# A change to a kernel

A Trainium2 kernel in raw Bass. Each change is traced through the code before it is run; then its result is given, and at the end why.

## The inputs

From the reference program:

~~~python
kernel_name = 'mk_flamingo_gated_d1_seqx_r4_d4e787'
~~~

The reference program's inputs, by name, type and shape:

~~~text
x: float32 [4, 512, 512]
ctx_512: float32 [4, 64, 128]
g_xattn: float32 [1]
g_ffn: float32 [1]
L0_xattn_Wq: float32 [512, 512]
L0_xattn_Wkv_expand: float32 [1024, 128]
L0_xattn_Wout: float32 [512, 512]
L0_ffn_gate_w: float32 [8, 512]
L0_ffn_w1: float32 [8, 256, 512]
L0_ffn_w2: float32 [8, 512, 256]
L0_ffn_w3: float32 [8, 256, 512]
L0_ffn_ws1: float32 [256, 512]
L0_ffn_ws2: float32 [512, 256]
L0_ffn_ws3: float32 [256, 512]
~~~

## The kernel

This version passes the check below. Parts that the changes do not touch are left out, as marked.

~~~python
from contextlib import ExitStack
import numpy as np
import concourse.bass as bass
import concourse.mybir as mybir
F32 = mybir.dt.float32
F16 = mybir.dt.float16
I32 = mybir.dt.int32
ALU = mybir.AluOpType
ACT = mybir.ActivationFunctionType
AX = mybir.AxisListType
PE_ENGINE = mybir.EngineType.PE
SP_ENGINE = mybir.EngineType.SP
# ... lines 13 to 15 left out
SK, L = 64, 128
NH, HD = 16, 32
E, INTER = 8, 256
TOK = B * SQ
NT = TOK // P
PER = SQ // P
# ... lines 22 to 31 left out
BLOCKS = LIST // P
# ... lines 33 to 48 left out
def block_program(nc, x, ctx_rows, gates, wq, wkv, wout, gate_w, experts, out):
    with ExitStack() as stack:
# ... lines 51 to 73 left out
        S = part(PER * NH * SK)
# ... lines 75 to 136 left out
        earlier = sb("earlier", [P, P], F16)
# ... lines 138 to 163 left out
        bank = [stack.enter_context(nc.psum_tensor(f"bank{n}", [P, 512], F32)) for n in range(8)]
        score_bank, turn_bank, mm_bank = bank[0:2], bank[2:4], bank[4:8]
# ... lines 166 to 193 left out
        own_step, sent_step, spot_step, row_hot, hots, sends, ld_listed, got0_hi, got0_step, lists_mm, got_ready = (
            sem(n) for n in ("own_step", "sent_step", "spot_step", "row_hot", "hots", "sends", "ld_listed", "got0_hi", "got0_step",
                             "lists_mm", "got_ready"))
# ... lines 197 to 199 left out
        z_mm, base_ready = sem("z_mm"), sem("base_ready")
# ... lines 201 to 267 left out
        def down_bank(f, i):
            if f < B - 2:
                return mm_bank[2 + i % 2]
            return (score_bank[1], mm_bank[2], mm_bank[3], mm_bank[2])[i] if f == B - 2 else mm_bank[3 - i % 2]
        def out_bank(b, i):
            return mm_bank[ATTEND_LAST[i] if isinstance(b, int) and b == B - 1 else i]
# ... lines 274 to 418 left out
        def _(pool):
# ... lines 420 to 427 left out
            pool.affine_select(out=ident[:, :], in_=ident[:, :], compare_op=ALU.not_equal, fill=1.0,
                               base=0, pattern=[[-1, P]], channel_multiplier=1).then_inc(consts, 1)
            pool.affine_select(out=earlier[:, :], in_=earlier[:, :], compare_op=ALU.is_gt, fill=0.0,
                               base=0, pattern=[[1, P]], channel_multiplier=-1).then_inc(consts, 1)
            pool.memset(kbd.bitcast(F32), 0.0).then_inc(consts, 1)
            pool.iota(first_high[:, :], pattern=[[-1, E]], base=E, channel_multiplier=0,
                      allow_small_or_imprecise_dtypes=True).then_inc(consts, 1)
            pool.iota(list_at[:, :], pattern=[[LIST, E]], base=0, channel_multiplier=0,
                      allow_small_or_imprecise_dtypes=True).then_inc(consts, 1)
            pool.iota(seen[:, :], pattern=[[LIST, E]], base=0, channel_multiplier=0,
                      allow_small_or_imprecise_dtypes=True).then_inc(consts, 1)
            pool.affine_select(out=before_e[:, :], in_=before_e[:, :], compare_op=ALU.is_ge, fill=0.0,
                               base=-BLOCKS, pattern=[[-BLOCKS, E]], channel_multiplier=1).then_inc(consts, 1)
            pool.affine_select(out=upto_e[:, :], in_=upto_e[:, :], compare_op=ALU.is_ge, fill=0.0,
                               base=0, pattern=[[-BLOCKS, E]], channel_multiplier=1).then_inc(consts, 1)
            pool.affine_select(out=not_last[:, :], in_=not_last[:, :], compare_op=ALU.is_gt, fill=0.0,
                               base=(E - 1) * BLOCKS, pattern=[[0, 1]], channel_multiplier=-1).then_inc(consts, 1)
            for n in range(2):
                pool.iota(pair[:, n, :, :, 0], pattern=[[P, PER], [0, 2]], base=(n - 2) * SQ - TOK,
                          channel_multiplier=1).then_inc(consts, 1)
            pool.iota(token[:, :], pattern=[[P, PER]], base=(B - 1) * SQ - TOK, channel_multiplier=1,
                      allow_small_or_imprecise_dtypes=True).then_inc(consts, 1)
            pool.iota(along[:, :], pattern=[[1, P]], base=0, channel_multiplier=0,
                      allow_small_or_imprecise_dtypes=True).then_inc(consts, 1)
            pool.iota(down_no[:, :], pattern=[[0, 1]], base=0, channel_multiplier=1,
                      allow_small_or_imprecise_dtypes=True).then_inc(consts, 1)
            pool.iota(spare_at[:, :], pattern=[[P, TILES]], base=0, channel_multiplier=1,
                      allow_small_or_imprecise_dtypes=True).then_inc(consts, 1)
            pool.iota(tile_no[:, :], pattern=[[1, TILES]], base=0, channel_multiplier=0,
# ... lines 457 to 479 left out
            def softmax_mask(b):
# ... lines 481 to 483 left out
                pool.affine_select(out=sv, in_=sv, compare_op=ALU.is_ge, fill=FILL, base=0,
# ... lines 485 to 586 left out
        def _(act):
            def hi(dst, src, scale=1.0):
                return nc.scalar.activation(dst, src, ACT.Copy, scale=scale)
            def fill_k(b):
                for n in range(GH):
                    rows = slice(n * HD, (n + 1) * HD)
                    last = hi(kbdv[rows, :, :, n % 2 * SK:(n % 2 + 1) * SK],
                              kc[rows, :, :, bass.ds(b, 1), :].rearrange("p h g b k -> p h g (b k)"))
                    last.then_inc(k_filled, 1)
# ... lines 596 to 615 left out
            def values_hi(b):
                act.wait_ge(v_mm, b + 1)
                hi(vc[:, 0, b, :], mm_bank[b][:, :], S_KV / (S_CTX * S_W)).then_inc(v_hi, 1)
# ... lines 619 to 631 left out
            def tanh_h(b, i):
                act.wait_ge(h_mm, 4 * b + i + 1)
                nc.scalar.activation(th[:, i % 2, :], mm_bank[i % 2][:, 0:INTER], ACT.Tanh,
# ... lines 635 to 668 left out
            def send_lists(g0, g1):
                act.wait_ge(sent_step, 3)
                for g in range(g0, g1):
# ... lines 672 to 711 left out
            def last_attention(b, f):
# ... lines 713 to 727 left out
                for n, g in enumerate(ATTEND_LAST):
                    act.wait_ge(a_mm, 4 * b + n + 1)
                    hi(aTv[:, 0, g, :], mm_bank[g][:, :], S_A / (S_P * S_KV)).then_inc(a_hi, 1)
# ... lines 731 to 756 left out
            def iteration(b, prev):
# ... lines 758 to 782 left out
                for g in range(NG):
                    act.wait_ge(a_mm, 4 * b + g + 1)
                    hi(aTv[:, 0, g, :], mm_bank[g][:, :], S_A / (S_P * S_KV)).then_inc(a_hi, 1)
# ... lines 786 to 804 left out
            def project_hi(b, g):
                act.wait_ge(q_mm, 4 * b + g + 1)
                hi(qTv[:, 0, g, :], mm_bank[g][:, :], S_Q / (S_LN * S_W)).then_inc(q_hi, 1)
# ... lines 808 to 898 left out
        def _(dve):
# ... lines 900 to 978 left out
            def values_lo(b):
                dve.wait_ge(v_hi, b + 1)
                lo(vc[:, 1, b, :], mm_bank[b][:, :], vc[:, 0, b, :], S_KV / (S_CTX * S_W)).then_inc(v_lo, 1)
            def turn_lo(b, kind, i):
                number, bank_ = turn_no(b, kind, i)
                dve.wait_ge(turned_hi, number)
                turn_halves(lambda dst, src, scale: lo(dst[1], src, dst[0], scale), kind, i, bank_).then_inc(turned_lo, 1)
# ... lines 986 to 1003 left out
            lg_bank = mm_bank[3][:, 0:PER * E].rearrange("p (i e) -> p i e", i=PER)
# ... lines 1005 to 1062 left out
            def hidden(b, i):
# ... lines 1064 to 1066 left out
                V.scalar_tensor_tensor(out=uu[:, s, :], in0=th[:, s, :], scalar=1.0, in1=mm_bank[s][:, 0:INTER],
                                       op0=ALU.add, op1=ALU.mult).then_inc(u_ready, 1)
                dve.wait_ge(u_ready, t + 1)
                V.scalar_tensor_tensor(out=gg[:, i, :], in0=uu[:, s, :], scalar=0.5 * S_G / (S_LN * S_W) ** 2,
                                       in1=mm_bank[s][:, INTER:2 * INTER], op0=ALU.mult,
                                       op1=ALU.mult).then_inc(g_ready, 1)
            def base(b, i):
                t = 4 * b + i
                dve.wait_ge(z_mm, t + 1)
                V.scalar_tensor_tensor(out=x_tile(t), in0=down_bank(b, i)[:, :], scalar=gl[:, 1:2],
                                       in1=x_tile(t), op0=ALU.mult, op1=ALU.add).then_inc(base_ready, 1)
# ... lines 1078 to 1082 left out
            def after_attention(f):
# ... lines 1084 to 1086 left out
                turn_lo(c, "x2", 1)
                norm2(f, 1)
            def feed_forward(f):
# ... lines 1090 to 1093 left out
                turn_lo(c, "x2", 2)
                hidden(f, 1)
                turn_lo(c, "x2", 3)
                turn_lo(c, "g", 0)
# ... lines 1098 to 1100 left out
                turn_lo(c, "x", 0)
                turn_lo(c, "g", 1)
                router_logits(f)
                base(f, 0)
                router_choose(f, 0)
                turn_lo(c, "x", 1)
                hidden(f, 3)
                turn_lo(c, "g", 2)
                router_choose(f, 1)
                turn_lo(c, "x", 2)
                turn_lo(c, "g", 3)
                base(f, 1)
                turn_lo(c, "x", 3)
                base(f, 2)
                base(f, 3)
            def last_attention(b, f):
# ... lines 1117 to 1119 left out
                turn_lo(b, "x2", 2)
                head_sum(b, 0)
                turn_lo(b, "x2", 3)
# ... lines 1123 to 1125 left out
                turn_lo(b, "g", 0)
# ... lines 1127 to 1132 left out
                for n, g in enumerate(ATTEND_LAST):
                    dve.wait_ge(a_hi, 4 * b + n + 1)
                    lo(aTv[:, 1, g, :], mm_bank[g][:, :], aTv[:, 0, g, :], S_A / (S_P * S_KV)).then_inc(a_lo, 1)
                turn_lo(b, "g", 1)
# ... lines 1137 to 1144 left out
                turn_lo(b + 1, "x2", 0)
                aggregate2(b, 1)
                turn_lo(b + 1, "x2", 1)
# ... lines 1148 to 1156 left out
            def last_place(b):
# ... lines 1158 to 1170 left out
                dve.wait_ge(pos_out, b + 1)
                V.tensor_tensor(tiles_e[:, 0, :], seen[:, :], list_at[:, :], ALU.subtract).then_inc(pick_step, 1)
                for k in range(2):
                    dve.wait_ge(route2_step, chosen - 1 + k)
                    last = step(V.tensor_reduce(last_slot[:, k, :], sel[:, k], AX.X, ALU.add))
                dve.wait_ge(pick_step, 1)
                V.tensor_scalar(tiles_i[:, 0, :], tiles_e[:, 0, :], float(P - 1), float(P), ALU.add,
                                ALU.max).then_inc(pick_step, 1)
                dve.wait_ge(route2_step, last)
                V.tensor_scalar(spot_i[:, 0, :], both(last_slot[:, :, :]), 7, None, ALU.arith_shift_right).then_inc(spot_step, 1)
                V.tensor_scalar(spot_i[:, 1, :], both(last_slot[:, :, :]), P - 1, None, ALU.bitwise_and).then_inc(spot_step, 1)
                dve.wait_ge(pick_step, 2)
                V.tensor_scalar(tiles_i[:, 1, :], tiles_i[:, 0, :], 7, None, ALU.arith_shift_right).then_inc(pick_step, 1)
                dve.wait_ge(spot_step, 2)
                V.tensor_copy(spot[:, :, :], spot_i[:, :, :]).then_inc(spot_step, 1)
                dve.wait_ge(pick_step, 3)
                V.tensor_copy(tiles_e[:, 1, :], tiles_i[:, 1, :]).then_inc(pick_step, 1)
            def rows_hot():
                dve.wait_ge(spot_step, 3)
                dve.wait_ge(img_lo, PARTS * len(IMAGE))
                for g in range(2 * PER):
                    V.tensor_scalar(in_row[:, g, :], along16[:, :], spot[:, 1, g:g + 1], None,
                                    ALU.is_equal).then_inc(row_hot, 1)
            def blocks_hot():
                for g in range(2 * PER):
                    V.tensor_scalar(send[:, 0, g, :], along16[:, :], spot[:, 1, g:g + 1], token[:, g % PER:g % PER + 1],
                                    ALU.is_equal, ALU.mult).then_inc(hots, 1)
                    V.tensor_scalar(in_block[:, g, :], along16[:, :], spot[:, 0, g:g + 1], None,
                                    ALU.is_equal).then_inc(hots, 1)
            def pick_tiles():
                dve.wait_ge(pick_step, 4)
                V.tensor_tensor(tiles_e[:, 2, :], tiles_e[:, 1, :], before_e[:, :], ALU.mult).then_inc(pick_step, 1)
                V.tensor_tensor(tiles_e[:, 3, :], tiles_e[:, 1, :], upto_e[:, :], ALU.mult).then_inc(pick_step, 1)
                dve.wait_ge(pick_step, 6)
                V.tensor_reduce(starts[:, 0:2], tiles_e[:, 2:4, :], AX.X, ALU.add).then_inc(pick_step, 1)
                dve.wait_ge(pick_step, 7)
                V.tensor_tensor(starts[:, 2:3], starts[:, 0:1], own[:, 1:2], ALU.add).then_inc(pick_step, 1)
                V.tensor_scalar(past[:, :], tile_no[:, :], starts[:, 1:2], 1.0 / BLOCKS, ALU.is_ge,
                                ALU.mult).then_inc(pick_ready, 1)
                V.scalar_tensor_tensor(out=order16[:, :], in0=starts[:, 1:2], scalar=not_last[:, :], in1=starts[:, 0:1],
                                       op0=ALU.mult, op1=ALU.subtract).then_inc(pick_ready, 1)
                dve.wait_ge(pick_step, 8)
                V.tensor_scalar(pick[:, :], tile_no[:, :], starts[:, 2:3], None, ALU.is_equal).then_inc(pick_ready, 1)
            def listed_before():
                dve.wait_ge(ld_listed, 16)
                V.tensor_copy(got0[:, 0, :], listed[:, :, 0]).then_inc(got0_step, 1)
                dve.wait_ge(got0_hi, 1)
                V.scalar_tensor_tensor(out=got0[:, 2, :], in0=listed[:, :, 1].bitcast(F32), scalar=S_SEND,
                                       in1=got0[:, 1, :], op0=ALU.mult, op1=ALU.subtract).then_inc(got0_step, 1)
            def add_lists():
                dve.wait_ge(got0_step, 2)
                dve.wait_ge(lists_mm, 1)
                V.tensor_tensor(got[:, :, :], score_bank[1][:, 0:3 * P].rearrange("p (v r) -> p v r", v=3), got0[:, :, :],
                                ALU.add).then_inc(got_ready, 1)
            def column(v):
                return score_bank[0][:, v * TILES:(v + 1) * TILES]
            def read_entries():
                dve.wait_ge(entry_mm, 1)
                V.tensor_scalar(entry[:, 0, :], column(0), float(TOK), None, ALU.add).then_inc(entry_ready, 1)
            def read_table():
                V.tensor_copy(tab[0:1, 0, :], score_bank[0][0:1, 3 * TILES:4 * TILES]).then_inc(table_ready, 1)
                V.tensor_scalar(tab[0:1, 1, :], score_bank[0][0:1, 4 * TILES:5 * TILES], 1.0, None,
                                ALU.add).then_inc(table_ready, 1)
            def read_weights():
                V.tensor_copy(found[:, 0, :], column(2)).then_inc(entry_step, 1)
                V.scalar_tensor_tensor(out=found[:, 1, :], in0=column(0), scalar=0.0, in1=spare_at[:, :],
                                       op0=ALU.is_ge, op1=ALU.mult).then_inc(entry_step, 1)
                dve.wait_ge(entry_step, 1)
                V.scalar_tensor_tensor(out=found[:, 2, :], in0=column(1), scalar=1.0, in1=found[:, 0, :],
                                       op0=ALU.mult, op1=ALU.add).then_inc(entry_step, 1)
                dve.wait_ge(entry_step, 2)
                V.scalar_tensor_tensor(out=entry[:, 1, :], in0=column(0), scalar=float(TOK), in1=found[:, 1, :],
                                       op0=ALU.add, op1=ALU.add).then_inc(weight_ready, 1)
                dve.wait_ge(entry_step, 3)
                V.tensor_scalar(weight[:, :], found[:, 2, :], gl[:, 1:2], 1.0 / S_SEND, ALU.mult,
                                ALU.mult).then_inc(weight_ready, 1)
            def last_feed_forward(f):
                c = f + 1
                norm2(f, 1)
                base(f - 1, 0)
# ... lines 1251 to 1258 stand in the diff
                last_place(f)
                hidden(f, 1)
                rows_hot()
# ... lines 1262 to 1273 stand in the diff
                base(f - 1, 3)
                read_weights()
                turn_lo(c, "g", 2)
                hidden(f, 3)
                base(f, 0)
                turn_lo(c, "g", 3)
                base(f, 1)
            def shared_lo_half(h):
                at = E * WE + h * (HALF // 2)
                dve.wait_ge(shared_hi, h + 1)
                lo(arena16[:, at + HALF:at + HALF + HALF // 2], shared_raw[h],
                   arena16[:, at:at + HALF // 2], S_W).then_inc(shared_lo, 1)
            def probabilities_lo(b, i):
                turn_lo(b, "p", 2 * i)
                turn_lo(b, "p", 2 * i + 1)
            def project_lo(b, g):
                dve.wait_ge(q_hi, 4 * b + g + 1)
                lo(qTv[:, 1, g, :], mm_bank[g][:, :], qTv[:, 0, g, :], S_Q / (S_LN * S_W)).then_inc(q_lo, 1)
            def iteration(b, prev):
                if prev is None:
                    head_max(b, 3)
                    head_sum(b, 0)
                else:
                    feed_forward(prev)
                    router_place(prev)
                    head_sum(b, 2)
                for kind, n in mix(b):
                    if kind == "q":
                        project_lo(b + 1, n)
                        if prev is None and n < 2:
                            head_sum(b, n + 1)
                    elif kind == "v":
                        values_lo(n)
                        if n == 0:
                            head_sum(b, 3)
                    else:
                        probabilities_lo(b, n)
                        if prev is not None and n == 0:
                            head_sum(b, 3)
                        if prev is None:
                            statistics1(((11, 12), (13,), (14,), (15,))[n])
                if prev is None:
                    aggregate1(3)
                for g in range(NG):
                    dve.wait_ge(a_hi, 4 * b + g + 1)
                    lo(aTv[:, 1, g, :], mm_bank[g][:, :], aTv[:, 0, g, :], S_A / (S_P * S_KV)).then_inc(a_lo, 1)
                if prev is None:
                    shared_lo_half(0)
                    shared_lo_half(1)
                    dve.wait_ge(gate_hi, 1)
                    lo(gate_s[:, 1].rearrange("p c e -> p (c e)"), gate_raw[:, :],
                       gate_s[:, 0].rearrange("p c e -> p (c e)"), S_W).then_inc(gate_lo, 1)
                head_max(b + 1, 0)
                x1_and_statistics(b, 0)
                if prev is None:
                    bias1(3)
                head_max(b + 1, 1)
                x1_and_statistics(b, 1)
                aggregate2(b, 0)
                norm2(b, 0)
                x1_and_statistics(b, 2)
                turn_lo(b + 1, "x2", 0)
                head_max(b + 1, 2)
                make_x1(b, 3)
            turn_lo(None, "x", 0)
            turn_lo(None, "x", 1)
            wq_low(0)
            turn_lo(None, "x", 2)
            turn_lo(None, "x", 3)
            wq_low(1)
            dve.wait_ge(ld_x1, 16)
            statistics1(range(PER, PER + 2))
            context_lo()
            project_lo(0, 0)
            statistics1(range(PER + 2, 2 * PER))
            aggregate1(2)
            project_lo(0, 1)
            bias1(2)
            keys_lo()
            dve.wait_ge(wout_hi, 1)
# ... lines 1354 to 1362 left out
            turn_lo(0, "x", 0)
            turn_lo(0, "x", 1)
            statistics1(range(10, 11))
            turn_lo(0, "x", 2)
            turn_lo(0, "x", 3)
# ... lines 1368 to 1399 left out
            base(B - 1, 2)
# ... lines 1401 to 1404 left out
            base(B - 1, 3)
# ... lines 1406 to 1410 left out
                    step(it, s)
            for s in range(RING):
                step(ROUNDS - 1, s, turn=s == 0, nxt=s < 2)
        @block.tensor
        def _(pe):
            def product(dst, pairs):
                steps = [(a(u), b(v)) for a, b in pairs for u, v in ((0, 0), (0, 1), (1, 0))]
                for n, (a, b) in enumerate(steps):
                    last = nc.tensor.matmul(dst, a, b, start=n == 0, stop=n == len(steps) - 1)
                return last
            def turn(dst, src, n):
                for c in range(n):
                    last = nc.tensor.transpose(dst[:, c * P:(c + 1) * P], src[:, c * P:(c + 1) * P], ident[:, :])
                return last
            def keys():
                pe.wait_ge(kv_lo, 2)
                for g in range(NG):
                    product(keys_bank(g).rearrange("p (b k) -> p b k", b=B),
                            [(lambda h, g=g: wkv_s[:, h, g * P:(g + 1) * P],
                              lambda h: ctx_s[:, h, :, 0, :])]).then_inc(k_mm, 1)
            def values(b):
                pe.wait_ge(q_lo, NG + b + 1)
                product(mm_bank[b][:, :],
                        [(lambda h, b=b: ctx_s[:, h, b].rearrange("p e k -> p (e k)"),
                          lambda h: wkv_s[:, h, D:2 * D])]).then_inc(v_mm, 1)
            def router(i0, i1):
                for i in range(i0, i1):
                    cols = mm_bank[3][:, i * E:(i + 1) * E]
                    last = product(cols, [(lambda h, c=c, i=i: x2T[:, h, c, i * P:(i + 1) * P],
                                           lambda h, c=c: gate_s[:, h, c, :]) for c in range(DC)])
                return last
            def shared_w(h, c):
                at = E * WE + h * HALF + c * D
                return arena16[:, at:at + D]
            def turn_tile(b, kind, i):
                number, bank_ = turn_no(b, kind, i)
                if turn_after(b, kind, i) > 0:
                    pe.wait_ge(turned_lo, turn_after(b, kind, i))
                elif b is not None:
                    pe.wait_ge(s_copied, 2 * NT)
                src = {"x": xn1, "x2": xn2, "p": S, "g": gg[:, i % PER, :]}[kind]
                n = IC if kind == "g" else DC
                if kind != "g":
                    src = src[:, i * D:(i + 1) * D]
                turn(bank_, src, n).then_inc(turned, 1)
            def split_done(b, kind, i):
                pe.wait_ge(turned_lo, turn_no(b, kind, i)[0])
            def hidden(f, i):
                split_done(f + 1, "x2", i)
                if i >= 2:
                    pe.wait_ge(g_ready, 4 * f + i - 1)
                product(mm_bank[i % 2][:, :], [(lambda h, c=c: x2T[:, h, c, i * P:(i + 1) * P],
                                                lambda h, c=c: shared_w(h, c)) for c in range(DC)]).then_inc(h_mm, 1)
            def turn_g(f, i):
                pe.wait_ge(g_ready, 4 * f + i + 1)
                turn_tile(f + 1, "g", i)
            def down(f, i):
                split_done(f + 1, "g", i)
                if f < B - 2:
                    if i == 1:
                        pe.wait_ge(lg_out, f + 1)
                    if i >= 2:
                        pe.wait_ge(base_ready, 4 * f + i - 1)
                elif (f, i) == (B - 2, 2):
                    pe.wait_ge(lg_out, B)
                elif f == B - 1 or i == 3:
                    pe.wait_ge(base_ready, 4 * f + i - 1)
                product(down_bank(f, i)[:, :], [(lambda h, c=c: gT[:, i, h, c, :],
                                                    lambda h, c=c: shared_w(h, DC + c))
                                                   for c in range(IC)]).then_inc(z_mm, 1)
            def count_pairs(f):
                pe.wait_ge(mask_ready, f + 1)
                if not isinstance(f, int) or f < B - 1:
                    pe.wait_ge(s_copied, 8 * f + 16)
                dst = score_bank[0]
                nc.tensor.matmul(dst[:, 0:PER * E], earlier[:, :], mask16[:, :], start=True, stop=False)
                for i in range(1, PER):
                    nc.tensor.matmul(dst[:, i * E:PER * E], ones16[:, :], mask16[:, 0:(PER - i) * E],
                                     start=False, stop=i == PER - 1)
                for i in range(PER):
# ... lines 1491 to 1504 stand in the diff
                pe.wait_ge(pick_ready, 3)
                nc.tensor.matmul(score_bank[0][0:1, column(3)], ones16[:, 0:1], past[:, :], start=True, stop=True)
                nc.tensor.matmul(score_bank[0][0:1, column(4)], order16[:, :], past[:, :], start=True, stop=True)
                pe.wait_ge(got_ready, 1)
                for v in range(3):
                    last = nc.tensor.matmul(score_bank[0][:, column(v)], got[:, v, :], pick[:, :],
                                            start=True, stop=True)
                last.then_inc(entry_mm, 1)
            def turn_x(b, i):
                pe.wait_ge(xn1_ready, (0 if b is None else 4 * b + 4) + i + 1)
                turn_tile(b, "x", i)
            def turn_x2(f, i):
                pe.wait_ge(xn2_ready, 4 * f + i + 1)
                turn_tile(f + 1, "x2", i)
            def scores(b, i):
                if not (isinstance(b, int) and b == 0 and i == 0):
                    pe.wait_ge(s_copied, 2 * (4 * b + i))
                for g in range(NG):
                    for n, (u, v) in enumerate(((0, 0), (0, 1), (1, 0))):
                        for half in range(2):
                            at = slice(half * P // 2, (half + 1) * P // 2)
                            ins = nc.tensor.matmul(score_bank[half][:, g * P:(g + 1) * P],
                                                   qTv[at, u, g, i * P:(i + 1) * P], kbdv[at, v, g, :],
                                                   start=n == 0, stop=n == 2)
                            if g == NG - 1 and n == 2:
                                ins.then_inc(s_mm, 1)
            def attend(b, g):
                for n, (u, v) in enumerate(((0, 0), (0, 1), (1, 0))):
                    for j in range(GH):
                        keys_at = slice(j % 2 * SK, (j % 2 + 1) * SK)
                        head = (g * GH + j) * HD
                        last = nc.tensor.matmul(mm_bank[g][j * HD:(j + 1) * HD, :],
                                                vc[keys_at, u, b, head:head + HD], PTv[keys_at, v, pair_of(g, j), :],
                                                start=n == 0, stop=n == 2)
                return last
            def project_out(b, i, order):
                for n, g in enumerate(order):
                    if i == 0:
                        pe.wait_ge(a_lo, 4 * b + n + 1)
                    for u, v in ((0, 0), (0, 1), (1, 0)):
                        last = nc.tensor.matmul(out_bank(b, i)[:, :], aTv[:, u, g, i * P:(i + 1) * P], woutv[:, v, g, :],
                                                start=n == 0 and u + v == 0, stop=n == NG - 1 and u == 1)
                last.then_inc(y_mm, 1)
            def project(b, g):
                product(mm_bank[g][:, :], [(lambda h, c=c: wqv[:, h, g, c, :],
                                            lambda h, c=c: xTv[:, h, c, :]) for c in range(DC)]).then_inc(q_mm, 1)
            def turn_probabilities(b, i):
                pe.wait_ge(p_ready, 4 * b + i + 1)
                turn_tile(b, "p", 2 * i)
                turn_tile(b, "p", 2 * i + 1)
            def feed_forward(f):
                c = f + 1
                turn_x2(f, 1)
                hidden(f, 0)
                scores(c, 3)
                turn_x2(f, 2)
                hidden(f, 1)
                turn_x2(f, 3)
                turn_g(f, 0)
                router(0, 2)
                hidden(f, 2)
                split_done(c, "x2", 3)
                router(2, 4).then_inc(lg_mm, 1)
                turn_x(c, 0)
                turn_g(f, 1)
                down(f, 0)
                hidden(f, 3)
                turn_x(c, 1)
                turn_g(f, 2)
                down(f, 1)
                turn_x(c, 2)
                turn_g(f, 3)
                down(f, 2)
                turn_x(c, 3)
                count_pairs(f)
                down(f, 3)
            def last_attention(b, f):
                turn_x2(f, 1)
                hidden(f, 0)
                scores(b, 3)
                turn_x2(f, 2)
                hidden(f, 1)
                turn_x2(f, 3)
                turn_g(f, 0)
                router(0, 2)
                hidden(f, 2)
                split_done(b, "x2", 3)
                router(2, 4).then_inc(lg_mm, 1)
                turn_probabilities(b, 0)
                hidden(f, 3)
                for i in range(1, PER):
                    turn_probabilities(b, i)
                keep_clock(2, mm_bank[2])
                split_done(b, "p", 2 * PER - 1)
                for g in ATTEND_LAST:
                    if g == 3:
                        pe.wait_ge(lg_out, f + 1)
                    if g < 2:
                        pe.wait_ge(g_ready, 4 * f + 3 + g)
                    attend(b, g).then_inc(a_mm, 1)
                turn_g(f, 1)
                for i in range(PER):
                    project_out(b, i, ATTEND_LAST)
                count_pairs(f)
                turn_x2(b, 0)
                turn_x2(b, 1)
            def last_feed_forward(f):
                c = f + 1
                down(f - 1, 0)
                hidden(f, 0)
                turn_x2(f, 2)
                turn_x2(f, 3)
                router(0, 2)
                turn_g(f - 1, 2)
                turn_g(f - 1, 3)
                down(f - 1, 1)
                split_done(c, "x2", 3)
                router(2, 4).then_inc(lg_mm, 1)
                hidden(f, 1)
                down(f - 1, 2)
                count_pairs(f)
# ... lines 1626 to 1635 stand in the diff
                turn_g(f, 3)
            def iteration(b, prev):
                if prev is None:
                    scores(b, 3)
                else:
                    feed_forward(prev)
                for kind, n in mix(b):
                    if kind == "q":
                        if n == 0:
                            split_done(b, "x", 3)
                        if prev is None:
                            pe.wait_ge(q_lo, n + 1)
                        elif n >= 2:
                            pe.wait_ge(base_ready, 4 * b + n - 3)
                        project(b + 1, n)
                    elif kind == "v":
                        values(n)
                    else:
                        turn_probabilities(b, n)
                split_done(b, "p", 2 * PER - 1)
                pe.wait_ge(v_lo, b + 1)
                for g in range(NG):
                    if prev is None:
                        pe.wait_ge(v_lo, g + 1)
                    else:
                        pe.wait_ge(q_lo, 4 * (b + 1) + g + 1)
                    attend(b, g).then_inc(a_mm, 1)
                pe.wait_ge(q_lo, 4 * (b + 2))
                pe.wait_ge(k_filled, GH * (b + 2))
                if prev is not None:
                    pe.wait_ge(pos_out, b)
                scores(b + 1, 0)
                if prev is None:
                    pe.wait_ge(wout_lo, 1)
                for i in range(PER):
                    project_out(b, i, range(NG))
                    if i < 2:
                        scores(b + 1, i + 1)
                    if i == 2:
                        if prev is None:
                            keep_clock(8, turn_bank[0])
                        turn_x2(b, 0)
            def keep_clock(n, dst):
                for _ in range(n):
                    nc.tensor.matmul(dst[:, 0:P], ident[:, :], ident[:, :], start=True, stop=True)
            pe.wait_ge(consts, 9)
            keep_clock(14, mm_bank[3])
            pe.wait_ge(ln1_power, 1)
            keep_clock(2, mm_bank[3])
            for i in range(PER):
                turn_x(None, i)
                if i > 0:
                    keep_clock(2, mm_bank[3])
            pe.wait_ge(wq_lo, 1)
            keep_clock(4, mm_bank[3])
            split_done(None, "x", 3)
            project(0, 0)
            project(0, 1)
            keys()
            pe.wait_ge(wq_lo, 2)
            project(0, 2)
            project(0, 3)
            pe.wait_ge(k_lo, NG)
            turn_x(0, 0)
            turn_x(0, 1)
            pe.wait_ge(q_lo, 1)
            keep_clock(5, mm_bank[0])
            pe.wait_ge(q_lo, 4)
            pe.wait_ge(k_filled, GH)
            scores(0, 0)
            turn_x(0, 2)
            turn_x(0, 3)
            scores(0, 1)
            keep_clock(4, mm_bank[0])
            scores(0, 2)
            keep_clock(4, mm_bank[0])
            iteration(0, None)
            pe.wait_ge(gate_lo, 1)
            pe.wait_ge(shared_lo, 2)
            for b in range(1, B - 1):
# ... lines 1716 to 1769 left out
            down(B - 1, 2)
            turn_rows(1, 1, 0)
            hidden_e(0, 0, e)
            down(B - 1, 3)
# ... lines 1774 to 1810 left out
~~~

## The check

Each version is built for the chip and then run in the instruction-level simulator with its race detector on. The run must end, and the outputs must be finite and agree with the reference within bounds. A version can fail by a data race, a semaphore race, a deadlock, NaN or inf, wrong values, a read of memory that it has not written, or a refusal by the build. The simulator fills memory that was never written with NaN and refuses most reads of bytes that still belong to an earlier tile.

## Change 1, to the kernel above

~~~diff
--- before.py
+++ after.py
@@ -1251,8 +1251,10 @@
                 hidden(f, 0)
                 turn_lo(c, "x2", 2)
                 turn_lo(c, "x2", 3)
+                turn_lo(f, "g", 2)
+                turn_lo(f, "g", 3)
+                base(f - 1, 1)
                 router_logits(f)
-                turn_lo(f, "g", 2)
                 router_choose(f, 0)
                 router_choose(f, 1)
                 sent_weights()
@@ -1262,12 +1264,10 @@
                 blocks_hot()
                 pick_tiles()
                 listed_before()
-                turn_lo(f, "g", 3)
                 add_lists()
                 turn_lo(c, "g", 0)
                 read_entries()
                 read_table()
-                base(f - 1, 1)
                 base(f - 1, 2)
                 hidden(f, 2)
                 turn_lo(c, "g", 1)
@@ -1491,14 +1491,15 @@
                     last = nc.tensor.matmul(dst[:, PER * E:PER * E + E], ones16[:, :], mask16[:, i * E:(i + 1) * E],
                                             start=i == 0, stop=i == PER - 1)
                 last.then_inc(pos_mm, 1)
-            def place_lists():
+            def place_lists(g0, g1):
                 pe.wait_ge(base_ready, 4 * (B - 2) + 1)
-                for g in range(2 * PER):
+                for g in range(g0, g1):
                     pe.wait_ge(hots, 2 * g + 2)
                     pe.wait_ge(sends, 2 * g + 2)
                     last = nc.tensor.matmul(score_bank[1][:, 0:3 * P].rearrange("p (v r) -> p v r", v=3),
                                             in_block[:, g, :], send[:, :, g, :], start=g == 0, stop=g == 2 * PER - 1)
-                last.then_inc(lists_mm, 1)
+                if g1 == 2 * PER:
+                    last.then_inc(lists_mm, 1)
             def find_entries():
                 def column(v):
                     return slice(v * TILES, (v + 1) * TILES)
@@ -1626,10 +1627,11 @@
                 hidden(f, 2)
                 turn_g(f, 0)
                 hidden(f, 3)
-                place_lists()
+                place_lists(0, PER)
+                down(f - 1, 3)
+                place_lists(PER, 2 * PER)
+                find_entries()
                 turn_g(f, 1)
-                find_entries()
-                down(f - 1, 3)
                 down(f, 0)
                 turn_g(f, 2)
                 down(f, 1)
~~~

### Trace

1. Hunks in order.
- DVE, first hunk: `turn_lo(f,"g",2)`, `turn_lo(f,"g",3)` and `base(f-1,1)` now stand before `router_logits(f)`. They touch the turn banks, `turned_hi`, `turned_lo`, `z_mm`, `base_ready`, mm_bank[2] and one x tile.
- DVE, second hunk: the old places of `turn_lo(f,"g",3)` and `base(f-1,1)` disappear.
- PE `place_lists(g0,g1)`: same matmuls into score_bank[1]; `lists_mm` is raised only when g1 is 2*PER = 8.
- PE order: place 0..3, `down(f-1,3)` into mm_bank[2], place 4..7, `find_entries`, `turn_g(f,1)`, `down(f,0)`.

2. Counts on DVE. Here f = B-1. The order of turns was x2 2, x2 3, g(f-1) 2, g(f-1) 3, g(f) 0, and it is the same afterwards, so each `turned_lo` value still names the same turn. The bases still run 0, 1, 2, 3 for f-1, then f, so `base_ready` = 4(B-2)+2 still means base(f-1,1).

3. Can the earlier `base(f-1,1)` wait for something behind `router_logits`? It waits `z_mm` >= 4(B-2)+2, raised by `down(f-1,1)`. PE issues that before `router(2, 4).then_inc(lg_mm, 1)`. For f-1 = B-2 and i = 1, `down` takes none of its bank waits, only `split_done` of g 1, handled in last_attention. Before it PE needs `turn_g(f-1,2)` and `turn_g(f-1,3)`. Their g_ready values had to exist already for router(2,4) to run. Their turn-bank waits are on earlier turns: if the two turn banks alternate, on x2 2 and x2 3, both placed ahead on DVE. No printed PE line closes a cycle here.

4. Do the two early `turn_lo` calls close a cycle through ACT? Each has `dve.wait_ge(turned_hi, number)`. PE has issued both transposes before router(2,4). ACT must then write both high halves without first waiting for DVE work that now follows, such as `sent_step` in `send_lists`. ACT's order here is left out. Old DVE order shows only that g 2 came before `router_choose` and g 3 before `add_lists`. A cycle is conceivable but no printed line shows one.

5. place_lists by hand. Call one, g = 0..3: `start` is true only at g 0, `stop` never; waits are hots 2, 4, 6, 8 and equal sends. Call two, g = 4..7: waits 10 to 16, `start` false, `stop` true at g 7, then `lists_mm` = 1. `last` is bound within the second call. The repeated wait on `base_ready` is already met.

6. Does `down(f-1,3)` break the open accumulation? Its group starts in mm_bank[2], while the lists accumulate in score_bank[1]. The Trainium skill's PSUM page says a first matmul clears written-bits only in its own 2 KiB bank and the quadrants it writes. The bits of score_bank[1] survive, and groups 4..7 add.

7. Is mm_bank[2] free then? `down_bank(B-2,1)` is mm_bank[2], read by base(f-1,1). `elif f == B - 1 or i == 3` waits base_ready 4(B-2)+2, raised by that reader. hidden(f,2) and hidden(f,3) use banks 0 and 1; down(f-1,2) uses bank 3. The next writer, down(f,1), is in 3-1 = bank 2 and waits base_ready 4(B-1), after base(f-1,3). Closed.

8. Would `down(f-1,3)` stall between the two halves? In the old DVE order base(f-1,1) followed `read_entries`, which would have formed a loop through add_lists and lists_mm. The new place before router_logits removes it. Its split wait on g(f-1) 3 is also early. Closed by the moved lines.

9. find_entries before `turn_g(f,1)`. It waits `pick_ready` 3 and `got_ready` 1. DVE reaches pick_tiles and add_lists without a turn of g(f) 1, and `turn_lo(c,"g",1)` comes after `read_table` and `hidden(f,2)`. `hots` needs hidden(f,1), whose product PE issued earlier. On ACT, `got0_hi` would have to precede the high half of g(f) 1; that order is left out too. `score_bank[0]` last held the counts, read in the place step before `pick_ready`; this dependency is unchanged.

10. Tail. `turn_g(f,1)` needs g_ready 4f+2 from hidden(f,1), met. down(f,0) into mm_bank[3] waits base_ready 4(B-2)+3; base(f-1,2) stands after read_table, which follows entry_mm, already issued. `z_mm` still counts down(f-1,3) before down(f,0), so each `base` meets its own product. No operand is new, and no removed line takes a wait away.

11. Weighing. The printed PE and DVE orders close without a cycle, and the banks and counts agree. The riskiest new access is down(f-1,3) amid the list accumulation, closed by its base_ready wait and by the separate bank. The remaining risk is a deadlock through the unprinted ACT order in steps 4 and 9. The forecast is a pass.

Verdict before the run: it passes the check (chance of passing: 73 in 100).

### Result

The version passed the check. It also gave the right result on a Trainium2 chip.

## Why change 1 passed

A near version failed with a data race:

~~~text
PsumBankConflict: PSUM bank conflict (core 0): DVE READ(bank7) and the earlier PE WRITE(bank7) both use PSUM bank 7, partitions 0-31, and nothing orders them: the earlier instruction is PE instruction #1821 and engine DVE is only synchronized with PE instructions through #1816.
Prior Instruction I-5121 :  PE Matmult out=[dt.float32@bank7_set:[[512, 128], [1, 128]]] in=[dt.float32@ident_set:[[128, 128], [1, 128]], dt.float32@ident_set:[[128, 128], [1, 128]]] start_tensor_calc=True stop_tensor_calc=True tile_size=(128, 128) tile_position=(0, 0) 
[cut]
~~~

From that version to this one:

~~~diff
--- before.py
+++ after.py
@@ -1633,5 +1633,4 @@
                 find_entries()
                 turn_g(f, 1)
-                keep_clock(3, mm_bank[3])
                 down(f, 0)
                 turn_g(f, 2)
~~~

The easiest place to break is the tail of PE's `last_feed_forward`, where `down(f, 0)` overwrites mm_bank[3], the printed bank 7 (`mm_bank` is `bank[4:8]`). That bank holds the product of `down(f-1, 2)`, because `down_bank(B-2, 2)` is mm_bank[3], until DVE's `base(f - 1, 2)` has read it. The guard is `elif f == B - 1 or i == 3: pe.wait_ge(base_ready, 4 * f + i - 1)`. For f = B-1, i = 0 it waits for 4(B-2)+3, the value that `base(f - 1, 2)` raises.

The near version put `keep_clock(3, mm_bank[3])` before `down(f, 0)`, so ahead of that wait. `keep_clock` has no wait. The message names an identity matmul, PE #1821, writing bank 7, and a DVE read of bank 7 synchronised with PE only through #1816. The reader is likely `base(f - 1, 2)`; the part of the message printed here does not name its line. The rule comes from the message, and the Trainium skill's PSUM page agrees: two engines on one bank and quadrant need an order.

mm_bank[2] has the like guard: `down(f-1, 3)` waits 4(B-2)+2, and the early `base(f - 1, 1)` can raise that before the lists are placed.

The trace in hindsight. Step 10 decided it: the `base_ready` wait of 4(B-2)+3 before `down(f,0)` is the one the near version's extra matmuls run ahead of. Step 7 closes mm_bank[2] and step 8 the loop that the moved `base(f-1,1)` avoids; their numbers recount correctly. Steps 4 and 9 rested on left-out ACT lines; the completed run settles that ACT's order closes no cycle here. Step 11 ranked `down(f-1,3)` as the riskiest access, while the near version's fault sat at the bank of `down(f,0)`.

To carry over. When PE work is reordered or filler matmuls are added around a shared PSUM bank, check that every write to the bank, filler included, stands behind the wait for the last DVE read of it.
